# A change to a kernel

A Trainium2 kernel in raw Bass. Each change is traced through the code before it is run; then its result is given, and at the end why.

## The inputs

From the reference program:

~~~python
kernel_name = 'mk_xattn_ffn_d1_seqx_r4_fa3e8d'
~~~

The reference program's inputs, by name, type and shape:

~~~text
x: float32 [8, 256, 512]
fside_S2_0: float32 [256]
ctx_2048: float32 [8, 256, 512]
L0_xattn_k: float32 [32, 512]
L0_ffn_gate_w: float32 [8, 512]
L0_ffn_shared_wg: float32 [704, 512]
L0_ffn_shared_wu: float32 [704, 512]
L0_ffn_shared_wd: float32 [512, 704]
L0_ffn_exp_wg: float32 [8, 352, 512]
L0_ffn_exp_wu: float32 [8, 352, 512]
L0_ffn_exp_wd: float32 [8, 512, 352]
~~~

## The kernel

This version passes the check below. Parts that the changes do not touch are left out, as marked.

~~~python
from contextlib import ExitStack
import concourse.bass as bass
from concourse import mybir
ALU = mybir.AluOpType
ACT = mybir.ActivationFunctionType
AX_X = mybir.AxisListType.X
F32 = mybir.dt.float32
F16 = mybir.dt.float16
I32 = mybir.dt.int32
U32 = mybir.dt.uint32
P = 128
B, S, L = 8, 256, 512
NH = 8
H = S // NH
LB = L // P
HG = 8
G = H // HG
RG = HG * NH
TG = B * RG
Q = TG // P
T = B * S
COLS = B * NH * NH
E = 8
FF = 352
FK = -(-FF // P)
SFF = 704
SM = -(-SFF // P)
HALF = SFF % P
SH_GU = LB * 2 * SFF
SH_W = SH_GU + SM * L
SH_PIECE = 1024
SH_PIECES = -(-SH_W // SH_PIECE)
EX_W = 2 * LB * FF + FK * L
EX_PARTS = 4
EX_PIECE = EX_W // EX_PARTS
TILES = 2 * T // P + E - 1
# ... lines 37 to 42 stand in the diff
WS = 256.0
SLOTS = -(-TILES // RING) * RING
CONST_W = 4 * P + 20 + SLOTS + Q + 1
KREV = L + P
SPLITS = 3
DVE_LOWS = (0, 1, 3, 5, 7, 9, 11) + tuple(range(2 * HG - 2, H, 2))
DOWN_AT = SM
def xattn_moe(nc, x, ctx, ctx_hidden, skip, krev, gate_w, shared_w, expert_w, consts, table0, zeros, out):
    split_filters = nc.dram_tensor("split_filters", [H, 2 * KREV], F16).ap()
    filters = bass.AP(split_filters.tensor, 0, [[2 * KREV, H], [1, P], [KREV, 2], [1, L]])
    first_filter = bass.AP(krev.tensor, krev.offset, [[1, P], [1, L]])
# ... lines 54 to 61 stand in the diff
        def sem(name):
            return stack.enter_context(nc.semaphore(name))
        ps = stack.enter_context(nc.psum_tensor("banks", [P, 8, 512], F32))
        arena = sb("arena", [P, E * EX_W], F32)
        place = [0]
        def carve(words):
            place[0] += words
            return arena[:, place[0] - words:place[0]]
        kv = [carve(LB * COLS) for _ in range(2)]
        kvh = [carve(LB * COLS // 2).bitcast(F16) for _ in range(SPLITS)]
        kvl = [carve(LB * COLS // 2).bitcast(F16) for _ in range(SPLITS)]
# ... lines 73 to 75 left out
        filt_raw = carve(L).bitcast(F16)
        filt = [carve(L).bitcast(F16) for _ in range(2)]
        ctx_tok = carve(Q * L).rearrange("p (q l) -> p q l", q=Q)
        x_tok2 = carve(Q * L).rearrange("p (q l) -> p q l", q=Q)
        filt_all = prod[0:H, 0:KREV]
        filt_split = prod[0:H, KREV:2 * KREV].bitcast(F16)
        place[0] = E * EX_W - SH_W
        shared_gu = carve(SH_GU)
        shared_d = carve(SH_W - SH_GU)
        gu_h, gu_l = shared_gu[:, 0:SH_GU // 2].bitcast(F16), shared_gu[:, SH_GU // 2:SH_GU].bitcast(F16)
        d_n = SH_W - SH_GU
# ... lines 87 to 93 stand in the diff
        silu = sb("silu", [P, 512], F32)
        hm = sb("hm", [P, 512], F32)
        skipped = [hm, silu]
        hTh = sb("hTh", [P, SM, TG], F16)
        hTl = sb("hTl", [P, SM, TG], F16)
        stages = sb("stages", [P, 2 * EX_PIECE], F32)
        stage = [stages[:, 0:EX_PIECE], stages[:, EX_PIECE:2 * EX_PIECE],
                 x_tok[1].rearrange("p q l -> p (q l)")[:, 0:EX_PIECE], mixT[:, 0:EX_PIECE]]
        early = {1: 3 * EX_W, 2: 4 * EX_W, 4: 5 * EX_W}
        order = [0, 2, 1] + list(range(3, E))
        def raw_piece(e, c):
            if e in early:
                return arena[:, early[e] + c * EX_PIECE:early[e] + (c + 1) * EX_PIECE]
            return stage[c]
        def high_done(e, c):
# ... lines 109 to 117 stand in the diff
        minus_half = con[:, 4 * P + 8:4 * P + 12]
        first_row = con[:, 4 * P + 12:4 * P + 20]
# ... lines 120 to 122 left out
        tok_ids = sb("tok_ids", [P, Q], I32)
        skip_col = sb("skip_col", [P, G], F32)
        gate_raw = sb("gate_raw", [P, LB * E], F32)
        gate_h = sb("gate_h", [P, LB * E], F16)
        gate_l = sb("gate_l", [P, LB * E], F16)
# ... lines 128 to 137 left out
        picked = sb("picked", [P, Q + 1, E], F16)
        masks16 = sb("masks16", [P, 2 * P], F16)
        before16, ones16 = masks16[:, 0:P], masks16[:, P:2 * P]
        rank = sb("rank", [P, Q, E], F32)
# ... lines 142 to 148 stand in the diff
        next_row = sb("next_row", [P, E], F32)
        n_i = sb("n_i", [1, E], I32)
        n_f = sb("n_f", [1, E], F32)
        n_end = sb("n_end", [1, E], F32)
        pad_row = sb("pad_row", [P, E], I32)
        past, past_n = (mixT[0:1, EX_PIECE + i * SLOTS * E:EX_PIECE + (i + 1) * SLOTS * E]
                        .rearrange("p (t e) -> p t e", e=E) for i in range(2))
        t_start = mixT[0:1, EX_PIECE + 2 * SLOTS * E:EX_PIECE + 2 * SLOTS * E + SLOTS]
        t_exp = sb("t_exp", [1, SLOTS], F32)
        t_row = sb("t_row", [1, SLOTS], F32)
        tile_row = sb("tile_row", [1, SLOTS], I32)
        tile_w = sb("tile_w", [1, SLOTS], I32)
        tile_need = sb("tile_need", [1, SLOTS], I32)
        tile_prev = sb("tile_prev", [1, SLOTS], I32)
        turned_rows = xf.rearrange("p t a c -> p (t a c)").bitcast(F32)
        x2 = x_tok2.rearrange("p q l -> p (q l)")
        hidden = [t.rearrange("p m c -> p (m c)").bitcast(F32)[:, TG:TG + SH_PIECE] for t in (hTh, hTl)]
        shared_stage = [turned_rows[:, 0:SH_PIECE], turned_rows[:, SH_PIECE:2 * SH_PIECE],
                        x2[:, 0:SH_PIECE], x2[:, SH_PIECE:2 * SH_PIECE], stage[0][:, 0:SH_PIECE],
                        stage[1][:, 0:SH_PIECE], x2[:, 0:SH_PIECE], hidden[0], hidden[1]]
        ids = [sb(f"ids{i}", [P, 2], I32) for i in range(RING)]
        xg = [normed[:, i, :].bitcast(F16).rearrange("p (a t) -> p a t", t=P) for i in range(RING)]
        yg = [turned_rows[:, i * L:(i + 1) * L] for i in range(RING)]
        by_token, by_hidden = ([t[:, EX_PIECE + i * FK * P:EX_PIECE + (i + 1) * FK * P].bitcast(F16) for i in range(2)]
                               for t in (x_tok[1].rearrange("p q l -> p (q l)"), mixT))
        whole = (FK - 1) * P
        hm_tail = slice(FK * P - FF + whole, FK * P)
# ... lines 176 to 195 left out
        early_in = {e: [sem(f"early_in{e}{c}") for c in range(EX_PARTS)] for e in early}
        init_done = sem("init_done")
# ... lines 198 to 204 stand in the diff
        added = [sem(f"added{i}") for i in range(2)]
        kv_ready = sem("kv_ready")
# ... lines 207 to 225 left out
        xf_high = sem("xf_high")
        xf_low = sem("xf_low")
        xf_in = sem("xf_in")
# ... lines 229 to 233 left out
        pair_ready = sem("pair_ready")
# ... lines 235 to 288 left out
        def turn_bank(name, g, k):
            n = sum(len(list(turns_of(*w))) for w in turn_order[:turn_order.index((name, g))])
            return bank[6 + (n + k) % 2]
# ... lines 292 to 317 left out
        def shared_piece(i, down, gate_up):
            if i >= DOWN_AT:
                return down[:, (i - DOWN_AT) * SH_PIECE:(i - DOWN_AT + 1) * SH_PIECE]
# ... lines 321 to 328 left out
        pieces_after = [[divmod(i, EX_PARTS) for i in range(3 * EX_PARTS + sum(split_after[:m]),
                                                            3 * EX_PARTS + sum(split_after[:m + 1]))]
                        for m in range(SM)]
# ... lines 332 to 334 left out
        def _(sp):
# ... lines 336 to 342 left out
            def load_context(g):
                sp.wait_ge(skip_done, Q * g)
                load_rows(ctx_tok, ctx_rows[g], ctx_in[g])
# ... lines 346 to 351 left out
            def load_shared(i):
                if i == DOWN_AT:
                    sp.dma_start(shared_raw(i)[:, L:SH_PIECE], shared_w[:, L:SH_PIECE]).then_inc(shared_in[i], 16)
                    for copy in range(2):
                        sp.dma_start(shared_raw(i)[copy * HALF:(copy + 1) * HALF, 0:L], shared_w[0:HALF, 0:L]
                                     ).then_inc(shared_in[i], 16)
                    return
                if i >= DOWN_AT:
                    sp.dma_start(shared_raw(i), shared_w[:, (i - DOWN_AT) * SH_PIECE:(i - DOWN_AT + 1) * SH_PIECE]
                                 ).then_inc(shared_in[i], 16)
                    return
                for half in range(shared_loads(i)):
                    at = shared_w.offset + d_n + half * (SFF - HALF) + i * P
                    sp.dma_start(as_piece(shared_raw(i), i)[:, :, half, :],
                                 bass.AP(shared_w.tensor, at, [shared_w.ap[0], [2 * SFF, LB], [1, P]])
                                 ).then_inc(shared_in[i], 16)
            def load_piece(e, c):
                done = early_in[e][c] if e in early else stage_in[c]
                sp.dma_start(raw_piece(e, c), expert_w[bass.ds(e, 1), :, c * EX_PIECE:(c + 1) * EX_PIECE]
# ... lines 371 to 376 left out
            def turn_rows(g):
                if g > 0:
                    sp.wait_ge(gu_ready, SM * g)
# ... lines 380 to 386 stand in the diff
                    sp.dma_start(x_tok[0][b2 * RG:(b2 + 1) * RG, 2 * half:2 * half + 2, :],
                                 x_rows[0].rearrange("(q t) r l -> t r q l", t=2)[b2][:, 2 * half:2 * half + 2, :]
# ... lines 389 to 395 left out
            sp.dma_start(gate_raw[:], gate_w).then_inc(small_in, 16)
            load_rows(ctx_tok, ctx_rows[0], ctx_in[0])
# ... lines 398 to 405 stand in the diff
            load_shared(1)
            load_shared(2)
# ... lines 408 to 423 left out
            for g in range(1, G):
# ... lines 425 to 442 left out
                elif g == 2:
                    sp.wait_ge(base_stored, 32)
                    load_rows(x_tok[0], x_rows[3], x_in[3])
                for h in range(5, HG + 2):
                    if s0 + h < H:
# ... lines 448 to 454 stand in the diff
            load_piece(0, 2)
            sp.wait_ge(mix_done, H)
# ... lines 457 to 465 left out
            sp.wait_ge(rows_sent, 16 * 2 * Q * (G - 1))
            load_expert(4)
# ... lines 468 to 491 stand in the diff
            def turn_hidden(t, slot):
                if not isinstance(t, int) or t >= 2:
# ... lines 494 to 499 left out
                sp.dma_start(by_hidden[slot].rearrange("p (a t) -> p a t", t=P), by_token[slot], transpose=True
                             ).then_inc(hidden_in[slot], 16)
# ... lines 502 to 527 left out
            sp.wait_ge(init_done, 48)
# ... lines 529 to 531 left out
        def _(pool):
            def outer(s, tiles=None):
# ... lines 534 to 539 left out
                for lb in range(LB):
                    a = slice(lb * B, (lb + 1) * B)
                    nc.gpsimd.tensor_tensor(
                        kv[s % 2][:, lb * COLS:(lb + 1) * COLS].rearrange("p (b j i) -> p b j i", i=NH, j=NH),
                        v[:, a, None, :].to_broadcast(shape), c[:, a, :, None].to_broadcast(shape),
                        ALU.mult).then_inc(kv_ready, 1)
            def first_inverse_root(half):
                q = slice(2 * half, 2 * half + 2)
                pool.wait_ge(first_var, half + 1)
                nc.gpsimd.tensor_tensor(rstd[:, q], var_eps[:, q], minus_half[:, q], ALU.pow).then_inc(first_rstd, 1)
            def low_parts(s):
                if s not in DVE_LOWS:
                    pool.wait_ge(kvh_ready, s + Q)
                    for lb in range(LB):
                        c = slice(lb * COLS, (lb + 1) * COLS)
# ... lines 555 to 558 left out
                nc.gpsimd.tensor_tensor(rstd[:], var_eps[:], minus_half, ALU.pow).then_inc(rstd_ready, 1)
            def place(q, k):
                return bass.IndirectOffsetOnAxis(ap=row[:, q, k:k + 1], axis=0)
# ... lines 562 to 576 stand in the diff
                                        shared_piece(i, d_h, gu_h), ALU.subtract).then_inc(shared_l, 1)
            def expert_low(e, c):
                pool.wait_ge(piece_h, high_done(e, c))
                at, raw = e * (2 * EX_W) + c * EX_PIECE, raw_piece(e, c)
                for i in range(2):
                    w = slice(i * EX_PIECE // 2, (i + 1) * EX_PIECE // 2)
# ... lines 583 to 588 stand in the diff
            pool.wait_ge(cT_in[0], 16)
            pool.wait_ge(tokT_done, Q)
# ... lines 591 to 593 left out
            for g in range(G):
                s0 = g * HG
                for h in range(HG):
# ... lines 597 to 599 left out
                        pool.wait_ge(cT_in[g + 1], 16)
                    if s0 + h + 2 < H:
# ... lines 602 to 609 stand in the diff
                        inverse_root(2 * g + 1)
                    for i in pieces_at.get((g, h), ()):
                        piece(i)
                if g == 0:
# ... lines 614 to 625 stand in the diff
                    pool.wait_ge(added[1 - slot % 2], other)
                pool.sem_inc(pool_passed, 1)
                if own is not None:
                    pool.wait_ge(added[slot % 2], own)
                pool.sem_inc(pool_passed, 1)
                pool.wait_ge(base_stored, 32 * G)
                nc.gpsimd.indirect_dma_start(
                    out=out, out_offset=bass.IndirectOffsetOnAxis(ap=ids[slot][:, 0:1], axis=0),
                    in_=yg[slot], in_offset=None, compute_op=ALU.add).then_inc(added[slot % 2], 16)
            def before_of(t):
                return pool.value_load(tile_prev[0:1, bass.ds(t, 1)], min_val=16, max_val=16 * TILES)
# ... lines 637 to 648 left out
        def _(pe):
# ... lines 650 to 680 left out
            def prepare(g, tiles=range(Q)):
                for q in tiles:
                    t = take()
                    pe.wait_ge(v_ready, Q * g + q + 1)
                    transpose_tile(t, lambda lb: normed[:, q, lb * P:(lb + 1) * P], tokT_ready)
# ... lines 686 to 693 left out
            def logits(g):
                turn[0] += Q
                t = take()
                pe.wait_ge(xf_in, 16 * Q * (g + 1))
# ... lines 698 to 713 left out
            def gate_up(g, m, banks=(GATE, UP), ahead=0):
                pe.wait_ge(hm_done, SM * g + m + 1 - ahead)
# ... lines 716 to 736 left out
            def down(g, q, first=0, end=SM):
                if q >= 2 and g < G - 1 and first == 0:
                    pe.wait_ge(base_ready, Q * g + q - 1)
                if q == 0:
                    pe.wait_ge(hm_done, SM * (g + 1) + (1 if g < G - 1 else 0))
                    pe.wait_ge(hl_ready, SM * (g + 1) - 1)
                    down_products(g, q, end=SM - 1)
                    pe.wait_ge(hl_ready, SM * (g + 1))
# ... lines 745 to 835 left out
            def tile_gate_up(t, slot, n, w):
                pe.wait_ge(rows_in[slot], 16 * n)
# ... lines 838 to 852 left out
            def tile_down(t, slot, n, w):
                if n is None:
                    pe.wait_ge(r_hl, t + 1)
                else:
                    pe.wait_ge(hidden_in[slot], 16 * n)
# ... lines 858 to 895 left out
        def _(act):
# ... lines 897 to 907 left out
            def first_filter_high():
                act.wait_ge(first_filt_in, 16)
                nc.scalar.activation(filt[0][:, 0:L].rearrange("p (t l) -> p t l", t=1),
                                     backward(filt_raw.bitcast(F32), 1), ACT.Copy, scale=WS).then_inc(first_filt_high, 1)
# ... lines 912 to 925 left out
            def layer_norm(src, done, tiles=range(Q)):
                for q in tiles:
                    nc.scalar.activation(normed[:, q, :], src[:, q, :], ACT.Identity, bias=shift[:, q:q + 1],
# ... lines 929 to 933 left out
            def turned(g, tiles=range(Q)):
                if g >= 2:
                    act.wait_ge(mix_done, HG * (g - 1))
                for q in tiles:
                    act.wait_ge(tokT_ready, Q * g + q + 1)
                    nc.scalar.copy(vT[g % 2].rearrange("p (a t) -> p a t", a=LB)[:, :, q * P:(q + 1) * P],
                                   turn_bank("prep", g, q).rearrange("p (a t) -> p a t", a=LB)
                                   ).then_inc(tokT_done, 1)
            def feed_norm(g):
# ... lines 943 to 956 stand in the diff
                                     ACT.Sigmoid, scale=1 / WS).then_inc(score_ready, 1)
            def gated(g, m, gate=GATE):
                act.wait_ge(gu_ready, SM * g + m + 1)
                p = slice(0, HALF if half_tile(m) else P)
                nc.scalar.activation(silu[p, :], gate[p, :], ACT.Silu, scale=1 / WS).then_inc(silu_ready, 1)
                act.wait_ge(hm_done, SM * g + m + 2)
                if g > 0:
                    act.wait_ge(down_ready, Q * g)
                elif m == 2:
                    act.wait_ge(shared_l, SH_PIECES)
                nc.scalar.copy(hTh[p, bass.ds(m, 1), :].rearrange("p o t -> p (o t)"), hm[p, :]).then_inc(hh_ready, 1)
            def expert(e, *parts):
                for c in parts or range(EX_PARTS):
                    high = experts[:, e * (2 * EX_W) + c * EX_PIECE:e * (2 * EX_W) + (c + 1) * EX_PIECE]
                    if e == 3 and c == 0:
                        act.wait_ge(piece_l_pool, EX_PARTS)
                    elif e == 4 and c == 0:
                        act.wait_ge(piece_l, low_count(2))
                    elif e == 5 and c == 0:
# ... lines 976 to 980 left out
                    nc.scalar.activation(high, raw_piece(e, c), ACT.Copy, scale=WS).then_inc(piece_h, 1)
            def expert_for_pool(e, c):
                act.wait_ge(early_in[e][c], 16)
                raw = raw_piece(e, c)
                at = e * (2 * EX_W) + c * EX_PIECE
                nc.scalar.activation(experts[:, at:at + EX_PIECE], raw, ACT.Copy, scale=WS)
                nc.scalar.activation(raw, raw, ACT.Copy, scale=WS).then_inc(piece_h, 1)
            def shared(i):
                act.wait_ge(shared_in[i], 16 * shared_loads(i))
                raw = shared_raw(i)
                nc.scalar.activation(shared_piece(i, d_h, gu_h), as_piece(raw, i), ACT.Copy, scale=WS)
                nc.scalar.activation(raw, raw, ACT.Copy, scale=WS).then_inc(piece_h, 1)
            act.wait_ge(filt_all_in, 16)
            nc.scalar.activation(filt_split[:, 0:KREV], filt_all, ACT.Copy, scale=WS).then_inc(filt_split_h, 1)
            nc.scalar.activation(filt_all, filt_all, ACT.Copy, scale=WS).then_inc(filt_split_h, 1)
# ... lines 996 to 1005 left out
            nc.scalar.activation(gate_h[:], gate_raw[:], ACT.Copy, scale=WS).then_inc(gate_split_h, 1)
# ... lines 1007 to 1067 left out
            def tile_silu(t):
                act.wait_ge(r_gate, t + 1)
                nc.scalar.activation(silu[:, 0:FF], bank[0][:, 0:FF], ACT.Silu, scale=1 / WS).then_inc(r_silu, 1)
            def tile_out(t, slot, n):
                act.wait_ge(ids_in[slot], 16 * n)
                act.wait_ge(r_down, t + 1)
                if n > 1 if isinstance(n, int) else True:
                    act.wait_ge(added[slot % 2], 16 * ((RING // 2) * (n - 2) + slot // 2 + 1))
                nc.scalar.activation(yg[slot], bank[4], ACT.Copy, scale=ids[slot][:, 1:2].bitcast(F32)
                                     ).then_inc(r_y, 1)
            def tile_high(t, slot, n):
                act.wait_ge(r_hm, t + 1)
                if not isinstance(n, int) or n > 0:
                    act.wait_ge(hidden_in[slot], 16 * n)
                nc.scalar.copy(by_token[slot][:, 0:FK * P], hm[:, 0:FK * P]).then_inc(r_hh, 1)
            def tile_turned_high(t, slot):
                act.wait_ge(r_hT, t - (TILES - TURNED_LAST) + 1)
                nc.scalar.copy(by_hidden[slot][:, 0:FK * P], bank[3][:, 0:FK * P]).then_inc(r_hh, 1)
# ... lines 1086 to 1108 left out
        def _(dve):
            steps = [0]
            def link(*ins):
                for i in ins:
                    i.then_inc(dve_step, 1)
                    steps[0] += 1
                dve.wait_ge(dve_step, steps[0])
# ... lines 1116 to 1125 left out
            def first_shift_by(half):
                q = slice(2 * half, 2 * half + 2)
                dve.wait_ge(first_rstd, half + 1)
                nc.vector.scalar_tensor_tensor(out=shift[:, q], in0=meanvar[:, q, 0], scalar=-1.0, in1=rstd[:, q],
                                               op0=ALU.mult, op1=ALU.mult).then_inc(first_shift, 1)
# ... lines 1131 to 1137 left out
            def first_outer(q):
# ... lines 1139 to 1145 left out
                for b in range(pairs_of):
                    a = slice(pairs_of * q + b, None, B)
                    last = nc.vector.tensor_tensor(to[:, :, b], v[:, :, b, None, :].to_broadcast(shape),
                                                   c[:, a, :, None].to_broadcast(shape), ALU.mult)
# ... lines 1150 to 1162 left out
            def products(s, h, g, blocks=range(LB)):
                if s > 0:
                    dve.wait_ge(mix_done, s)
                for n in blocks:
                    dve.wait_ge(conv_ready, LB * s + n + 1)
                    c = heads(cT[g % 2])[:, n * B:(n + 1) * B, h * NH:(h + 1) * NH]
                    nc.vector.tensor_tensor(
                        prod[:, n * COLS:(n + 1) * COLS].rearrange("p (b j i) -> p b j i", i=NH, j=NH),
                        bank[n].rearrange("p (b j i) -> p b j i", i=NH, j=NH),
                        c[:, :, None, :].to_broadcast([P, B, NH, NH]), ALU.mult).then_inc(prod_done, 1)
# ... lines 1173 to 1177 left out
            def tile_moments(src, tiles):
                link(*[nc.vector.bn_stats(stats[:, q, :], src[:, q, :]) for q in tiles])
            def moments(src, tiles=range(Q)):
                tile_moments(src, tiles)
                link(*[nc.vector.bn_aggr(meanvar[:, q, :], stats[:, q, :]) for q in range(Q)])
                nc.vector.tensor_scalar(var_eps[:], meanvar[:, :, 1], EPS, None, ALU.add).then_inc(var_ready, 1)
            def shift_by(done):
                nc.vector.scalar_tensor_tensor(out=shift[:], in0=meanvar[:, :, 0], scalar=-1.0, in1=rstd[:],
                                               op0=ALU.mult, op1=ALU.mult).then_inc(done, 1)
# ... lines 1187 to 1192 left out
            def skip_product(g, q):
                if q >= 2:
                    dve.wait_ge(skipsum_ready, Q * g + q - 1)
                if g > 0:
                    dve.wait_ge(hl_ready, SM * (g - 2) + 4 + q // 2 if g > 1 else 1 + q // 2)
                dve.wait_ge(v_ready, Q * g + q + 1)
                dve.wait_ge(ctx_in[g], 32)
                nc.vector.scalar_tensor_tensor(out=skipped[q % 2][:], in0=ctx_tok[:, q, :], scalar=skip_col[:, g:g + 1],
                                               in1=normed[:, q, :], op0=ALU.mult, op1=ALU.mult).then_inc(skip_ready, 1)
            def skip_term(g, q):
                dve.wait_ge(skipsum_ready, Q * g + q + 1)
                t, r = turn_bank("skip", g, q), x_tok[g % 3][:, q, :]
                link(nc.vector.tensor_tensor(t, t, ctx_tok[:, q, :], ALU.mult))
                nc.vector.tensor_tensor(r, t, r, ALU.add).then_inc(skip_done, 1)
            def feed_low(g, tiles=range(Q)):
# ... lines 1208 to 1214 stand in the diff
                link(*[nc.vector.max(top[:, q, :], score[:, q, :]) for q in range(Q)])
                link(*[nc.vector.max_index(topi[:, q, :], top[:, q, :], score[:, q, :]) for q in range(Q)])
                link(nc.vector.tensor_copy(topf[:], topi[:, :, 0:2]))
                shape = [P, Q, 2, E]
                for k in range(2):
# ... lines 1220 to 1222 left out
                    link(i)
                nc.vector.tensor_tensor(picked[:, 0:Q, :], onehot[:, :, 0, :], onehot[:, :, 1, :], ALU.add
                                        ).then_inc(picked_ready, 1)
# ... lines 1226 to 1232 stand in the diff
                                             next_row[:, None, :].to_broadcast([P, Q, E]), ALU.add))
                nc.vector.tensor_tensor(next_row[:], next_row[:], t[:, Q * E:(Q + 1) * E], ALU.add
                                        ).then_inc(rank_used, 1)
                for k in range(2):
                    i = nc.vector.tensor_tensor(rankhot[:, :, k, :], onehot[:, :, k, :], rank[:], ALU.mult)
                    link(i)
                link(nc.vector.tensor_reduce(rowf[:], rankhot[:], AX_X, ALU.add))
                link(nc.vector.tensor_copy(row[:], rowf[:]),
                     nc.vector.tensor_scalar(pad_row[:], next_row[:], part_no, None, ALU.add),
                     nc.vector.tensor_scalar(tok_ids[:], row_base, float(RG * g), None, ALU.add),
                     nc.vector.tensor_tensor(wsum[:], top[:, :, 0], top[:, :, 1], ALU.add))
# ... lines 1244 to 1252 stand in the diff
                link(nc.vector.tensor_scalar(n_i[:], n_f[:], float(P - 1), None, ALU.add))
                link(nc.vector.tensor_scalar(n_i[:], n_i[:], P.bit_length() - 1, None, ALU.arith_shift_right))
                link(nc.vector.tensor_copy(n_f[:], n_i[:]))
                link(nc.vector.tensor_tensor_scan(n_end[:], ones[0:1, 0:E], n_f[:], 0.0, ALU.mult, ALU.add))
                shape = [1, SLOTS, E]
                link(nc.vector.tensor_tensor(past[:], tile_no[:, :, None].to_broadcast(shape),
                                             n_end[:, None, :].to_broadcast(shape), ALU.is_ge))
                link(nc.vector.tensor_tensor(past_n[:], past[:], n_f[:, None, :].to_broadcast(shape), ALU.mult),
                     nc.vector.tensor_reduce(t_exp[:], past[:], AX_X, ALU.add))
                link(nc.vector.tensor_reduce(t_start, past_n[:], AX_X, ALU.add),
                     nc.vector.scalar_tensor_tensor(out=t_row[:], in0=t_exp[:], scalar=float(EROWS // P), in1=tile_no,
                                                    op0=ALU.mult, op1=ALU.add))
                link(nc.vector.tensor_tensor(t_row[:], t_row[:], t_start, ALU.subtract),
                     nc.vector.tensor_scalar(tile_w[:], t_exp[:], float(E - 1), float(2 * EX_W), ALU.min, ALU.mult))
                link(nc.vector.tensor_scalar(t_start, t_exp[:], float(E - 1), None, ALU.min),
                     nc.vector.tensor_scalar(tile_prev[:], tile_no, 1.0, None, ALU.add))
                follows = slice(1, SLOTS)
                link(nc.vector.tensor_scalar(tile_need[:], t_start, 1.0, float(EX_PARTS), ALU.max, ALU.mult),
                     nc.vector.tensor_tensor(t_exp[:, follows], t_exp[:, follows], t_start[:, 0:SLOTS - 1], ALU.is_equal),
                     nc.vector.tensor_scalar(tile_prev[:], tile_prev[:], 1, None, ALU.arith_shift_right))
                link(nc.vector.tensor_copy(t_start, tile_prev[:]))
                link(nc.vector.tensor_tensor(t_start[:, follows], t_start[:, follows], t_exp[:, follows], ALU.subtract))
                link(nc.vector.tensor_scalar(tile_prev[:], t_start, 16.0, None, ALU.mult))
                nc.vector.tensor_scalar(tile_row[:], t_row[:], float(E * EROWS // P), float(P), ALU.min, ALU.mult
                                        ).then_inc(tiles_ready, 1)
            def gated(g, m, up=UP):
                dve.wait_ge(silu_ready, SM * g + m + 1)
                if not isinstance(m, int) or SM * g + m > 0:
                    dve.wait_ge(hl_ready, SM * g + m)
                p = slice(0, HALF if half_tile(m) else P)
                if half_tile(m):
                    up = GATE[HALF:2 * HALF, :]
                nc.vector.scalar_tensor_tensor(out=hm[p, :], in0=up, scalar=1 / WS, in1=silu[p, :], op0=ALU.mult,
                                               op1=ALU.mult).then_inc(hm_done, 1)
                dve.wait_ge(hh_ready, SM * g + m + 1)
                one = "p o t -> p (o t)"
                low = hTh[HALF:2 * HALF, 0:1, :] if half_tile(m) else hTl[p, bass.ds(m, 1), :]
                nc.vector.tensor_tensor(low.rearrange(one), hm[p, :], hTh[p, bass.ds(m, 1), :].rearrange(one), ALU.subtract
                                        ).then_inc(hl_ready, 1)
            def add_shared(g, q):
                dve.wait_ge(down_ready, Q * g + q + 1)
                r = x_tok[g % 3][:, q, :]
                nc.vector.scalar_tensor_tensor(out=r, in0=down_bank(g, q), scalar=1 / WS, in1=r, op0=ALU.mult,
                                               op1=ALU.add).then_inc(base_ready, 1)
            def mixed(g):
                for q in range(Q):
# ... lines 1299 to 1305 left out
                    nc.vector.scalar_tensor_tensor(out=r, in0=turn_bank("out", g, q), scalar=1 / WS, in1=r,
                                                   op0=ALU.mult, op1=ALU.add).then_inc(x1_done, 1)
# ... lines 1308 to 1312 left out
            def expert_piece(e, c):
                at = e * (2 * EX_W) + c * EX_PIECE
                dve.wait_ge(piece_h, high_done(e, c))
                nc.vector.scalar_tensor_tensor(
                    out=experts[:, bass.ds(at + EX_W, EX_PIECE)], in0=raw_piece(e, c), scalar=WS,
                    in1=experts[:, bass.ds(at, EX_PIECE)], op0=ALU.mult, op1=ALU.subtract).then_inc(piece_l, 1)
# ... lines 1319 to 1349 left out
            for h in range(1, HG):
# ... lines 1351 to 1358 left out
                elif h == 3:
                    dve.wait_ge(gate_split_h, 1)
                    nc.vector.scalar_tensor_tensor(out=gate_l[:], in0=gate_raw[:], scalar=WS, in1=gate_h[:],
                                                   op0=ALU.mult, op1=ALU.subtract).then_inc(gate_split_l, 1)
# ... lines 1363 to 1440 left out
            ups = (UP, bank[1])
            for m in range(SM):
# ... lines 1443 to 1452 stand in the diff
            add_shared(G - 1, 1)
            for e, c in pieces_last[2:]:
                expert(e, c)
            def tile_gated(t):
# ... lines 1457 to 1460 left out
                nc.vector.scalar_tensor_tensor(out=hm[:, 0:whole], in0=bank[1][:, 0:whole], scalar=1 / WS,
                                               in1=silu[:, 0:whole], op0=ALU.mult, op1=ALU.mult)
                nc.vector.scalar_tensor_tensor(out=hm[:, hm_tail], in0=bank[1][:, whole:FF], scalar=1 / WS,
                                               in1=silu[:, whole:FF], op0=ALU.mult, op1=ALU.mult).then_inc(r_hm, 1)
            def tile_low(t, slot):
                dve.wait_ge(r_hm, t + 1)
                dve.wait_ge(r_hh, t + 1)
                nc.vector.tensor_tensor(by_token[slot][:, FK * P:2 * FK * P], hm[:, 0:FK * P],
                                        by_token[slot][:, 0:FK * P], ALU.subtract).then_inc(r_hl, 1)
            def tile_turned_low(t, slot):
                dve.wait_ge(r_hh, t + 1)
                nc.vector.tensor_tensor(by_hidden[slot][:, FK * P:2 * FK * P], bank[3][:, 0:FK * P],
                                        by_hidden[slot][:, 0:FK * P], ALU.subtract).then_inc(r_hl, 1)
            nc.vector.tensor_scalar(hm[:, whole:FK * P - FF + whole], iota8[:, 0:1].to_broadcast([P, FK * P - FF]),
                                    0.0, None, ALU.mult)
# ... lines 1476 to 1492 left out
def constants():
    import numpy as np
    con = np.zeros((P, CONST_W), np.float32)
# ... lines 1496 to 1503 left out
    con[:, c + 12:c + 20] = np.arange(E) * EROWS
# ... lines 1505 to 1507 left out
    table = np.zeros((TROWS, 2), np.int32)
    table[:, 0] = T + np.arange(TROWS) % P
    return con, table, np.zeros((P, L), np.float32)
def kernel(x, fside_S2_0, ctx_2048, L0_xattn_k, L0_ffn_gate_w, L0_ffn_shared_wg, L0_ffn_shared_wu, L0_ffn_shared_wd,
# ... lines 1512 to 1524 left out
    con, table, zeros = constants()
# ... lines 1526 to 1550 left out
~~~

## The check

Each version is built for the chip and then run in the instruction-level simulator with its race detector on. The run must end, and the outputs must be finite and agree with the reference within bounds. A version can fail by a data race, a semaphore race, a deadlock, NaN or inf, wrong values, a read of memory that it has not written, or a refusal by the build. The simulator fills memory that was never written with NaN and refuses most reads of bytes that still belong to an earlier tile.

## Change 1, to the kernel above

~~~diff
--- before.py
+++ after.py
@@ -37,6 +37,8 @@
 TURNED_LAST = 2
 EROWS = T + P
 TROWS = E * EROWS + P
+ROW_W = 2 * L + 16
+SLOT = slice(L, L + 2)
 RING = 4
 EPS = 1e-5
 ROUTE_SCALE = 2.5
@@ -54,8 +56,8 @@
     x_rows = x.rearrange("b (g r) l -> g b r l", r=RG)
     ctx_rows = ctx.rearrange("b (g r) l -> g b r l", r=RG)
     out_rows = out[0:T, :].rearrange("(b g r) l -> g b r l", b=B, g=G)
-    pair_rows = nc.dram_tensor("pair_rows", [TROWS, 2 * L], F16).ap()
-    table = nc.dram_tensor("pair_table", [TROWS, 2], I32).ap()
+    pair_words = nc.dram_tensor("pair_rows", [TROWS, ROW_W // 2], I32).ap()
+    pair_rows = pair_words.bitcast(F16)
     with ExitStack() as stack:
         def sb(name, shape, dt):
             return stack.enter_context(nc.sbuf_tensor(name, shape, dt))
@@ -87,7 +89,8 @@
         d_h, d_l = shared_d[:, 0:d_n // 2].bitcast(F16), shared_d[:, d_n // 2:d_n].bitcast(F16)
         experts = arena[:, :].bitcast(F16)
         x_tok = [sb(f"x_tok{i}", [P, Q, L], F32) for i in range(2)] + [x_tok2]
-        normed = sb("normed", [P, Q, L], F32)
+        normed_rows = sb("normed", [P, Q * ROW_W // 2], F32)
+        normed = normed_rows[:, 0:Q * L].rearrange("p (q l) -> p q l", q=Q)
         mixT = sb("mixT", [P, LB * TG], F32)
         xf = sb("xf", [P, 2, LB, TG], F16)
         xfh, xfl = xf[:, 0], xf[:, 1]
@@ -109,9 +112,10 @@
             return SH_PIECES + order.index(e) * EX_PARTS + c + 1
         def low_count(e):
             return EX_PARTS * (e if e > 1 else 1)
-        kept = [b.bitcast(F16).rearrange("p (q t l) -> p q t l", q=Q, t=2)
-                for b in (stages[:, 0:Q * L], stages[:, 0:Q * L], ctx_tok.rearrange("p q l -> p (q l)"),
-                          normed.rearrange("p q l -> p (q l)"))]
+        kept_in = [stages[:, 0:Q * ROW_W // 2]] * (G - 1) + [normed_rows[:, :]]
+        kept = [b.bitcast(F16).rearrange("p (q w) -> p q w", q=Q) for b in kept_in]
+        kept_words = [b.bitcast(I32).rearrange("p (q w) -> p q w", q=Q) for b in kept_in]
+        first_slot = [b.rearrange("p (q w) -> p q w", q=Q)[:, :, L:L + 2] for b in kept_in]
         con = sb("con", [P, CONST_W], F32)
         ident, block8, before, ones = (con[:, i * P:(i + 1) * P] for i in range(4))
         iota8 = con[:, 4 * P:4 * P + 8]
@@ -142,7 +146,7 @@
         rankhot = sb("rankhot", [P, Q, 2, E], F32)
         rowf = sb("rowf", [P, Q, 2], F32)
         row = sb("row", [P, Q, 2], I32)
-        pair = sb("pair", [P, Q, 2, 2], I32)
+        second_slot = sb("second_slot", [P, Q, 2], F32)
         wsum = sb("wsum", [P, Q], F32)
         winv = sb("winv", [P, Q], F32)
         wtop = sb("wtop", [P, Q, 2], F32)
@@ -198,7 +202,7 @@
         base_stored = sem("base_stored")
         rows_sent = sem("rows_sent")
         pads_sent = sem("pads_sent")
-        pairs_stored = sem("pairs_stored")
+        slots_moved = sem("slots_moved")
         ids_in = [sem(f"ids_in{i}") for i in range(RING)]
         rows_in = [sem(f"rows_in{i}") for i in range(RING)]
         hidden_in = [sem(f"hidden_in{i}") for i in range(2)]
@@ -380,7 +384,7 @@
                 for q in range(Q):
                     sp.wait_ge(xf_low, Q * g + q + 1)
                     sp.dma_start(xf[:, :, :, q * P:(q + 1) * P].rearrange("p t a c -> p (t a) c"),
-                                 kept[g][:, q].rearrange("p t l -> p (t l)"), transpose=True).then_inc(xf_in, 16)
+                                 kept[g][:, q, 0:2 * L], transpose=True).then_inc(xf_in, 16)
             sp.dma_start(filt_all, krev).then_inc(filt_all_in, 16)
             for half in range(2):
                 for b2 in range(2):
@@ -398,8 +402,8 @@
             sp.wait_ge(filt_stored, 16)
             load_filter(1)
             load_rows(x_tok[1], x_rows[1], x_in[1])
-            sp.dma_start(table, table0).then_inc(init_done, 16)
-            sp.dma_start(pair_rows[E * EROWS:TROWS, :], zeros.bitcast(F16)).then_inc(init_done, 16)
+            sp.dma_start(pair_words[E * EROWS:TROWS, SLOT], table0[0:P, :]).then_inc(init_done, 16)
+            sp.dma_start(pair_rows[E * EROWS:TROWS, 0:2 * L], zeros.bitcast(F16)).then_inc(init_done, 16)
             sp.dma_start(out[T:T + P, :], zeros).then_inc(init_done, 16)
             load_hidden(1)
             load_shared(0)
@@ -448,7 +452,7 @@
                         load_filter(s0 + h)
                     if g == 1 and h == HG - 1:
                         load_context(2)
-            sp.wait_ge(rows_sent, 16 * 2 * Q * 2)
+            sp.wait_ge(rows_sent, 16 * 2 * Q * (G - 1))
             load_piece(0, 0)
             load_piece(0, 1)
             sp.wait_ge(base_stored, 32 * 2)
@@ -468,24 +472,24 @@
             sp.wait_ge(pair_ready, G)
             for e in range(E):
                 r = sp.value_load(pad_row[0:1, e:e + 1], min_val=0, max_val=TROWS - P)
-                sp.dma_start(pair_rows[bass.ds(r, P), :], kept[G - 1][:, 0].rearrange("p t l -> p (t l)")
-                             ).then_inc(pads_sent, 16)
+                sp.dma_start(pair_rows[bass.ds(r, P), 0:2 * L], kept[G - 1][:, 0, 0:2 * L]).then_inc(pads_sent, 16)
+                sp.dma_start(pair_words[bass.ds(r, P), SLOT], table0[0:P, :]).then_inc(pads_sent, 16)
             load_expert(5)
             def row_of(t):
                 return sp.value_load(tile_row[0:1, bass.ds(t, 1)], min_val=0, max_val=TROWS - P)
             def load_tile(t, slot):
-                sp.dma_start(xg[slot], pair_rows[bass.ds(row_of(t), P), :], transpose=True).then_inc(rows_in[slot], 16)
+                sp.dma_start(xg[slot], pair_rows[bass.ds(row_of(t), P), 0:2 * L], transpose=True
+                             ).then_inc(rows_in[slot], 16)
             def load_ids(t, slot):
-                sp.dma_start(ids[slot][:], table[bass.ds(row_of(t), P), :]).then_inc(ids_in[slot], 16)
+                sp.dma_start(ids[slot][:], pair_words[bass.ds(row_of(t), P), SLOT]).then_inc(ids_in[slot], 16)
             sp.wait_ge(tiles_ready, 1)
-            sp.wait_ge(pads_sent, 16 * E)
+            sp.wait_ge(pads_sent, 16 * 2 * E)
             sp.wait_ge(rows_sent, 16 * 2 * Q * G)
             load_tile(0, 0)
             load_tile(1, 1)
             load_expert(6)
             load_tile(2, 2)
             load_tile(3, 3)
-            sp.wait_ge(pairs_stored, 16 * 2 * Q * G)
             for t in range(RING):
                 load_ids(t, t)
             load_expert(E - 1)
@@ -562,15 +566,16 @@
             def send_rows(g):
                 pool.wait_ge(pair_ready, g + 1)
                 pool.wait_ge(xf_low, Q * (g + 1))
-                for q in range(Q):
-                    for k in range(2):
-                        nc.gpsimd.indirect_dma_start(out=pair_rows, out_offset=place(q, k), in_=kept[g][:, q].rearrange("p t l -> p (t l)"),
+                pool.wait_ge(slots_moved, g + 2)
+                for k in range(2):
+                    if k == 1:
+                        pool.wait_ge(rows_sent, 16 * Q * (2 * g + 1))
+                        nc.gpsimd.tensor_copy(first_slot[g].bitcast(I32), second_slot[:].bitcast(I32)
+                                              ).then_inc(slots_moved, 1)
+                        pool.wait_ge(slots_moved, g + 3)
+                    for q in range(Q):
+                        nc.gpsimd.indirect_dma_start(out=pair_words, out_offset=place(q, k), in_=kept_words[g][:, q],
                                                      in_offset=None).then_inc(rows_sent, 16)
-            def send_pairs():
-                for q in range(Q):
-                    for k in range(2):
-                        nc.gpsimd.indirect_dma_start(out=table, out_offset=place(q, k), in_=pair[:, q, k, :],
-                                                     in_offset=None).then_inc(pairs_stored, 16)
             def piece(i):
                 pool.wait_ge(piece_h, i + 1)
                 nc.gpsimd.tensor_tensor(shared_piece(i, d_l, gu_l), as_piece(shared_raw(i), i),
@@ -583,6 +588,8 @@
                     last = nc.gpsimd.tensor_tensor(experts[:, at + EX_W:at + EX_W + EX_PIECE][:, w], raw[:, w],
                                                    experts[:, at:at + EX_PIECE][:, w], ALU.subtract)
                 last.then_inc(piece_l_pool, 1)
+            nc.gpsimd.memset(stages[:, SH_PIECE:EX_PIECE], 0.0).then_inc(slots_moved, 1)
+            nc.gpsimd.memset(normed_rows[:, Q * L:Q * ROW_W // 2], 0.0).then_inc(slots_moved, 1)
             pool.wait_ge(const_in, 16)
             first_inverse_root(0)
             first_inverse_root(1)
@@ -602,8 +609,6 @@
                         outer(s0 + h + 2)
                     if g == 0 and h == 2:
                         inverse_root(1)
-                    elif h == 0 and g >= 2:
-                        send_pairs()
                     elif g > 0 and h == 1:
                         inverse_root(2 * g)
                     elif 0 < g < G - 1 and h == 4:
@@ -614,12 +619,10 @@
                     pool.wait_ge(init_done, 48)
                 else:
                     send_rows(g - 1)
-            send_pairs()
             inverse_root(2 * G - 1)
             for c in range(EX_PARTS):
                 expert_low(1, c)
             send_rows(G - 1)
-            send_pairs()
             def add_tile(t, slot, own, other):
                 pool.wait_ge(r_y, t + 1)
                 if other is not None:
@@ -943,14 +946,14 @@
                 act.wait_ge(shift_ready, g + 1)
                 if g == 0:
                     act.wait_ge(shared_l, 6)
-                elif g == 1:
-                    act.wait_ge(rows_sent, 16 * 2 * Q)
+                elif g < G - 1:
+                    act.wait_ge(rows_sent, 16 * 2 * Q * g)
                 for q in range(Q):
                     if q >= 2:
                         act.wait_ge(xf_low, Q * g + q - 1)
                     x, by = x_tok[g % 3][:, q, :], dict(bias=shift[:, q:q + 1], scale=rstd[:, q:q + 1])
                     nc.scalar.activation(turn_bank("feed", g, q), x, ACT.Identity, **by).then_inc(xf_ready, 1)
-                    nc.scalar.activation(kept[g][:, q, 0, :], x, ACT.Identity, **by).then_inc(xf_high, 1)
+                    nc.scalar.activation(kept[g][:, q, 0:L], x, ACT.Identity, **by).then_inc(xf_high, 1)
             def scores(g):
                 act.wait_ge(logit_ready, g + 1)
                 nc.scalar.activation(score[:], turn_bank("xf", g, 0)[:, 0:Q * E].rearrange("p (q e) -> p q e", e=E),
@@ -1208,7 +1211,7 @@
                 for q in tiles:
                     dve.wait_ge(xf_ready, Q * g + q + 1)
                     dve.wait_ge(xf_high, Q * g + q + 1)
-                    nc.vector.tensor_tensor(kept[g][:, q, 1, :], turn_bank("feed", g, q), kept[g][:, q, 0, :],
+                    nc.vector.tensor_tensor(kept[g][:, q, L:2 * L], turn_bank("feed", g, q), kept[g][:, q, 0:L],
                                             ALU.subtract).then_inc(xf_low, 1)
             def pick(g):
                 dve.wait_ge(score_ready, g + 1)
@@ -1226,7 +1229,6 @@
             def pairs(g):
                 t = turn_bank("rank", g, 0)
                 if g > 0:
-                    dve.wait_ge(pairs_stored, 16 * 2 * Q * g)
                     dve.wait_ge(rows_sent, 16 * 2 * Q * g)
                 dve.wait_ge(rank_ready, g + 1)
                 link(nc.vector.tensor_tensor(rank[:], t[:, 0:Q * E].rearrange("p (q e) -> p q e", e=E),
@@ -1244,9 +1246,10 @@
                 link(nc.vector.tensor_scalar(wsum[:], wsum[:], 1e-20, None, ALU.add))
                 link(nc.vector.reciprocal(winv[:], wsum[:]))
                 link(nc.vector.tensor_tensor(wtop[:], top[:, :, 0:2], winv[:, :, None].to_broadcast([P, Q, 2]), ALU.mult))
-                link(nc.vector.tensor_scalar(pair[:, :, :, 1].bitcast(F32), wtop[:], ROUTE_SCALE / WS, None, ALU.mult),
-                     nc.vector.tensor_copy(pair[:, :, 0, 0], tok_ids[:]))
-                nc.vector.tensor_copy(pair[:, :, 1, 0], tok_ids[:]).then_inc(pair_ready, 1)
+                slots = (first_slot[g], second_slot[:])
+                link(*[nc.vector.tensor_scalar(slots[k][:, :, 1], wtop[:, :, k], ROUTE_SCALE / WS, None, ALU.mult)
+                       for k in range(2)], nc.vector.tensor_copy(slots[0][:, :, 0].bitcast(I32), tok_ids[:]))
+                nc.vector.tensor_copy(slots[1][:, :, 0].bitcast(I32), tok_ids[:]).then_inc(pair_ready, 1)
             def tile_table():
                 dve.wait_ge(rank_used, G)
                 link(nc.vector.tensor_tensor(n_f[:], next_row[0:1, :], first_row[0:1, :], ALU.subtract))
@@ -1443,10 +1446,10 @@
                 gated(G - 1, m, ups[m % 2])
                 if m == 0:
                     pairs(G - 1)
+                if m == SM - 1:
+                    tile_table()
                 for e, c in pieces_after[m]:
                     expert(e, c)
-                if m == 3:
-                    tile_table()
             for e, c in pieces_last[0:2]:
                 expert(e, c)
             add_shared(G - 1, 0)
~~~

### Trace

1. The hunks, in order.
- `ROW_W` = 1040 fp16 = 520 words; `SLOT` = words 512:514.
- `pair_rows` becomes a view of `pair_words` [TROWS, 520] I32; `table` goes.
- `normed` becomes the first 2048 words of `normed_rows` [P, 2080].
- `kept` is `stages[:, 0:2080]` for g = 0..2 and `normed_rows` for g = 3; `kept_words` and `first_slot` are views of it.
- `pair` gives way to `second_slot`; `pairs_stored` to `slots_moved`.
- `turn_rows` reads `kept[g][:, q, 0:2 * L]`.
- Init DMAs fill the last P rows; `init_done` still gets 3 × 16.
- SP waits `rows_sent` 16·2·Q·(G−1) before `load_piece(0, 0)`.
- Pad DMAs double; `pads_sent` wait doubles; `load_ids` reads `pair_words`.
- `send_rows` sends whole 520-word rows in two passes with a slot copy between; `send_pairs` goes.
- Two Pool memsets increment `slots_moved`.
- `feed_norm`, `feed_low` and `pairs` use the new views.
- `tile_table` moves from m = 3 to m = SM−1.

2. Constants. H = 32, G = 4, RG = 64, TG = 512, Q = 4, T = 4096/2 = 2048, SM = 6, EX_W = 2·4·352 + 3·512 = 4352, EX_PIECE = 1088, so `stages` has 2176 words. EROWS = 2176, TROWS = 17536. Q·ROW_W/2 = 2080 ≤ 2176, in bounds.

3. Space. `normed` grows by 32 words (128 B per partition); `pair` (64 B) is replaced by `second_slot` (32 B). Net growth is 96 B; several allocations are left out, so the total cannot be formed.

4. Who writes every word of a sent row for g = 0..2? Row q covers words 520q..520q+520: 512 of data, 2 of slot, 6 of padding. Data comes from `feed_norm` and `feed_low`, the slot from `pairs`. Padding lies at 514:520, 1034:1040, 1554:1560, 2074:2080. `shared_stage[4]` is `stage[0][:, 0:1024]`, words 0:1024, and `shared_stage[5]` is words 1088:2112; those cover the padding of rows 0, 2 and 3. The gap 1024:1088 is exactly `stages[:, SH_PIECE:EX_PIECE]`, which the first memset fills, and it holds row 1's padding. The mapping `shared_raw` is left out; the `shared_l, 6` wait in `feed_norm(0)` fits pieces 4 and 5 being those. No word is unwritten.

5. The same for g = 3. Padding at 514:520, 1034:1040, 1554:1560 lies inside `normed` (0:2048), written by `layer_norm`; 2074:2080 lies in 2048:2080, the second memset. All under the tensor `normed`.

6. Are the memsets ordered before later writers? `kept[0][:, 1]` spans 520:1032 and `kept[0][:, 2]` starts at 1040, so ACT and DVE write into 1024:1088. The memsets are Pool's first instructions and carry `then_inc(slots_moved, 1)`, but ACT never waits on `slots_moved`. `feed_norm(0)` waits `shared_l` ≥ 6, which later Pool instructions increment on completion. The Trainium skill, "GPSIMD Engine Reference", says each core serves its own 16 partitions and takes instructions in turn, and an instruction completes only when all eight cores are done, so each core has passed its share of the memset by then. That the memset's writes have landed is inferred from this, not stated. Pool itself first waits on the memsets in `send_rows(0)`, `slots_moved` ≥ 2, which follows `xf_low` ≥ 4, that is after the ACT writes. For `normed_rows`, `feed_norm(2)` waits `rows_sent` 256, which follows that Pool wait, so g = 3 is ordered explicitly. The `stages` memset remains the thin spot.

7. `slots_moved` by hand. Memsets give 2. g = 0: wait 2, copy, wait 3. g = 1: wait 3, copy, wait 4. g = 3: wait 5, copy, wait 6. Could the two memset increments be confused? The only wait touching them asks for the full 2. Each later increment is issued after the wait for the preceding value. Clean.

8. `rows_sent` by hand. g = 0: pass k = 0 issues 4 DMAs, 64; the wait is 16·4·1 = 64, with nothing else in flight; pass k = 1 brings 128. g = 1: pass 0 adds to 192 = 16·4·3. Could g = 1's pass 0 be in flight with g = 0's pass 1, blurring the waits at 128? `send_rows(1)` waits `pair_ready` ≥ 2, and `pairs(1)` waits `rows_sent` ≥ 128 first. g = 3: wait 448, total 512 = 16·2·4·4. Every wait value is a full count.

9. The slot copy. It overwrites `first_slot[g]` after pass 0 has fully landed (the wait of step 8), reads `second_slot` after `pair_ready`, which is attached to the last `second_slot` write, the others being behind `link`. Pass 1 waits for the copy. `pairs(g+1)` rewrites `second_slot` and `first_slot` after `rows_sent` 128(g+1), which follows both the copy and pass 1. `turn_rows` reads only 0:2L of each row, clear of the slot words. An I32 to I32 copy of fp32 weight bits may pass through fp32; the skill does not say for Pool's copy. The weights are near 0.005; rounding to 24 significant bits of a pattern near 2^30 drops about six low bits, roughly 4e-6 relative, and token ids below 2048 are exact. Harmless either way.

10. Reuse of `stages` for g = 2. `feed_norm(2)` now waits 256, so group 1's sends are done; group 1's transposes precede `logits(1)`, hence `pairs(1)`, hence those sends. SP's `load_piece(0, 0)` into `stage[0]` now waits 384. A cycle? `send_rows(2)` runs at the end of Pool's g = 3 loop and needs `pair_ready` 3 and `xf_low` 12. SP's `load_filter` calls for g = 3 come before the wait, and the passing code already had a 384 wait a few lines further on. Lines 457 to 465 between them are left out. Expert 0 is consumed by `piece_h` counts after the shared pieces, late in the kernel. No printed wait closes a cycle. `feed_norm(2)` needing `send_rows(1)`: Pool issues it at the end of loop g = 2; `feed_norm(1)` has the same shape with `send_rows(0)`; ACT's call sites are left out.

11. Slot words against `normed`. `first_slot[3]` at words 512:514, 1032:1034, 1552:1554 overlaps `normed` tiles 1 to 3; `pairs(3)` follows `feed_norm(3)`, which already overwrote that range, through the logits. `xg` views of `normed` are loaded after `pads_sent` 256 and `rows_sent` 512.

12. Pad rows. Formerly `table0` prefilled the whole table; now each expert's P rows from `pad_row` get `table0[0:P]`, ids T..T+127, weight 0. They start at `next_row`, past every real row, so they overlap no scatter; EROWS = T + P leaves room. A tile reads at most 127 rows past the last real one, all covered. Ids within a tile stay unique. Data and slot DMAs hit disjoint columns. `load_ids` follows the waits on `pads_sent` and `rows_sent`; the order of `init_done` for the dummy rows runs through Pool's g = 0 wait and `rows_sent`.

13. Removed waits. `pairs_stored` guarded `pair`, `row` and `table`; `rows_sent` now guards all successors. `pool.wait_ge(init_done, 48)` stays.

14. `tile_table` at m = 5 waits `rank_used` 4, met by `pairs(3)`; `tiles_ready` comes later, and `gated(3, 5)` precedes it. DVE's expert pieces for m = 3, 4 need SP loads: `load_expert(5)` is issued before SP's `tiles_ready` wait, `load_expert(6)` after. If `pieces_after[3]` or `[4]` held expert 6, SP and DVE would lock; `split_after` is left out. Pieces begin at index 12 (expert 3), so this needs more than 12 pieces within five steps.

15. DMA legality. The transposes now have a row pitch of 2080 B, a multiple of 32 and of 16 elements; the SBUF destinations are unchanged. Slot DMAs move 8 B runs, 128 descriptors.

16. Weighing. No fault is certain. Possible ones, by order met: the `stages` memset against ACT's write, ordered through `shared_l`; then a lock from the moved `tile_table` or the raised SP wait, both resting on unseen lines. The riskiest new access is the slot copy over `first_slot[g]`, closed by `pool.wait_ge(rows_sent, 16 * Q * (2 * g + 1))`. The version is expected to pass.

Verdict before the run: it passes the check (chance of passing: 70 in 100).

### Result

The version passed the check.

## Why change 1 passed

A near version read memory that it had not written, or went out of bounds:

~~~text
RuntimeError: Attempt to read data for sbuf tensor stages (id: 16) accessed memory that's partially uninitialized
~~~

From that version to this one:

~~~diff
--- before.py
+++ after.py
@@ -567,4 +567,5 @@
                 pool.wait_ge(pair_ready, g + 1)
                 pool.wait_ge(xf_low, Q * (g + 1))
+                pool.wait_ge(slots_moved, g + 2)
                 for k in range(2):
                     if k == 1:
@@ -572,5 +573,5 @@
                         nc.gpsimd.tensor_copy(first_slot[g].bitcast(I32), second_slot[:].bitcast(I32)
                                               ).then_inc(slots_moved, 1)
-                        pool.wait_ge(slots_moved, g + 1)
+                        pool.wait_ge(slots_moved, g + 3)
                     for q in range(Q):
                         nc.gpsimd.indirect_dma_start(out=pair_words, out_offset=place(q, k), in_=kept_words[g][:, q],
@@ -588,4 +589,6 @@
                                                    experts[:, at:at + EX_PIECE][:, w], ALU.subtract)
                 last.then_inc(piece_l_pool, 1)
+            nc.gpsimd.memset(stages[:, SH_PIECE:EX_PIECE], 0.0).then_inc(slots_moved, 1)
+            nc.gpsimd.memset(normed_rows[:, Q * L:Q * ROW_W // 2], 0.0).then_inc(slots_moved, 1)
             pool.wait_ge(const_in, 16)
             first_inverse_root(0)
~~~

The weak place is `in_=kept_words[g][:, q]` in `send_rows`. It reads all 520 words of a row, but `feed_norm`, `feed_low` and `pairs` write only 514. Six padding words per row need another writer.

In `stages` the padding lies at 514:520, 1034:1040, 1554:1560 and 2074:2080. The shared staging covers 0:1024 and 1088:2112, likely through `shared_raw`, which is left out. Row 1's padding falls in the gap 1024:1088. `nc.gpsimd.memset(stages[:, SH_PIECE:EX_PIECE], 0.0)` fills exactly that gap, and `pool.wait_ge(slots_moved, g + 2)` holds the first send until it is complete.

The near version lacks both lines, and its message reports `stages` as "partially uninitialized". The read is likely `kept_words[0][:, 1]`; the message names no instruction. The rule comes from the check and the message: every byte that a DMA like this one reads must have been written, used or not.

The second memset does the same for 2074:2080 of `normed_rows`; its absence alone is not run. Only `0:2 * L` and `SLOT` are read back from the rows, so the padding would likely be harmless on a chip (not run).

The trace in hindsight. Step 4 decided it: row 1's padding, 1034:1040, is covered by the `stages` memset. Step 16 named the slot copy as riskiest; the near run failed at the padding.

Step 11 is false in "`feed_norm(3)`, which already overwrote that range": it writes words 520q to 520q+256 and leaves the slot words untouched. Step 6 misstates one range: `kept[0][:, 1]` spans 520:1040, and 520:1032 is only its data part.

Steps 4, 10 and 14 rested on left-out lines (`shared_raw`, ACT's call sites, `split_after`); steps 6 and 9 rested on inference. The run shows no lock from the 384 wait or the moved `tile_table`, and no race on the memset of step 6. The completion order of that memset and the exactness of Pool's I32 copy stay open for the chip.

To carry over. When a row is widened with padding and a DMA sends the whole row, list the padding words of every row in every buffer it is carved from. Find a writer for each range under that tensor and a wait that puts the write before the DMA.
